# A change to a kernel

A Trainium2 kernel in raw Bass. Each change is traced through the code before it is run; then its result is given, and at the end why.

## The inputs

From the reference program:

~~~python
kernel_name = 'mk_xattn_ffn_d2_seqx_r8_2553f0'
~~~

The reference program's inputs, by name, type and shape:

~~~text
x: float32 [16, 64, 256]
ctx_512: float32 [16, 64, 64]
L0_ffn_router_w: float32 [8, 256]
L0_ffn_gate_w: float32 [8, 512, 256]
L0_ffn_up_w: float32 [8, 512, 256]
L0_ffn_down_w: float32 [8, 256, 512]
L1_xattn_Wq: float32 [2048, 256]
L1_xattn_w_kc_q: float32 [16, 128, 192]
L1_xattn_w_kc_kv: float32 [16, 128, 64]
L1_xattn_W_qr: float32 [16, 192, 64]
L1_xattn_W_kr: float32 [16, 64, 64]
L1_xattn_Wo: float32 [256, 2048]
L1_ffn_weight: float32 [256, 256]
L1_ffn_scale: float32 [256]
L1_ffn_expert_masks: float32 [32, 256, 256]
L1_ffn_router_w: float32 [32, 256]
~~~

## The kernel

This version passes the check below. Parts that the changes do not touch are left out, as marked.

~~~python
from contextlib import ExitStack
import numpy as np
import concourse.bass as bass
from concourse import mybir
F32, F32R, BF16, I32, U32 = mybir.dt.float32, mybir.dt.float32r, mybir.dt.bfloat16, mybir.dt.int32, mybir.dt.uint32
ALU, ACT, AX = mybir.AluOpType, mybir.ActivationFunctionType, mybir.AxisListType
P = 128
NT = 8
H = 256
S = 64
NPAIR = 16
NKV = 8
HD = 8
KVW = 2 * 2 * 4 * S
KV_TILE = KVW + 2 * NKV * 2 * (HD + 1)
EPS = 1e-5
MAGIC = 1.5 * 2.0 ** 23
NE = 8
# ... lines 19 to 21 left out
QMAX = 127.0
NE_D = 32
# ... lines 24 to 29 stand in the diff
QD = 192
NUNIT = 6
# ... lines 32 to 34 left out
SBUF_BASE, SBUF_END = 16512, 229344
C_IOTA, C_ROW, C_TILE, C_KCOS, C_KSIN, C_QCOS = 0, 128, 129, 137, 201, 265
C_W = C_QCOS + 3 * 2 * S
Q_SCALE = float(np.float32(1.0) / np.sqrt(np.float32(HD)))
class Chain:
    def __init__(self, eng, sem):
        self.eng, self.sem, self.base, self.n = eng, sem, 0, 0
# ... lines 42 to 47 left out
        self.base, self.n = self.start + i * per, 0
    def leave(self, trips, per):
        assert self.n == per, (self.n, per)
        self.base, self.n = self.start + trips * per, 0
class Routing:
    def __init__(self, sb, s, n_e, n_blk, choices):
        n = choices * NT
        self.n_e, self.n_blk, self.choices = n_e, n_blk, choices
        self.logits = sb(f"logits{s}", [P, NT, n_e])
        self.top = sb(f"top{s}", [P, NT, 8])
        self.top_i = sb(f"top_i{s}", [P, NT, 8], U32)
        self.top_f = sb(f"top_f{s}", [P, NT, choices])
        self.hot = sb(f"hot{s}", [P, choices, NT, n_e])
        self.hot_b = sb(f"hot_b{s}", [P, NT, n_e], BF16)
        self.base = sb(f"base{s}", [P, NT, n_e])
        self.counts = sb(f"counts{s}", [P, 3, n_e])
        self.counts_i = sb(f"counts_i{s}", [P, 2, n_e], I32)
        self.picked = sb(f"picked{s}", [P, NT, n_e])
        self.pos = sb(f"pos{s}", [P, 3, n])
        self.pos_i = sb(f"pos_i{s}", [P, n], I32)
        self.y_index = sb(f"y_index{s}", [P, n], U32)
        self.at_row = sb(f"at_row{s}", [P, n, P], BF16)
# ... lines 70 to 76 stand in the diff
        def sb(name, shape, dt=F32):
            n = int(np.prod(shape[1:])) * (2 if dt == BF16 else 4)
            at = place[0]
            place[0] = (at + n + 31) // 32 * 32
            places[name] = at
            return nc.alloc_sbuf_tensor_at(name, shape, dt, offset=at)
        def over(name, base, shape, dt):
            return nc.alloc_sbuf_tensor_at(name, shape, dt, offset=places[base])
        def sem(name):
            return ctx.enter_context(nc.semaphore(name))
        bank = [ctx.enter_context(nc.psum_tensor(f"bank{i}", [P, 512], F32)) for i in range(8)]
        X = sb("X", [P, NT, H])
        ctx_sb = sb("ctx_sb", [P, 3 * NT, S])
        ctxn, ctx2 = ctx_sb[:, 0:NT], ctx_sb[:, NT:]
        cst = sb("cst", [P, C_W])
        ident = sb("ident", [P, P], BF16)
        stats = sb("stats", [P, NT, 6])
        mv = sb("mv", [P, NT, 2])
        var = sb("var", [P, NT])
        half_bits = sb("half_bits", [P, NT], I32)
        rstd = sb("rstd", [P, NT])
        root_tmp = sb("root_tmp", [P, 2, NT])
        identf = sb("identf", [P, P])
        ones = sb("ones", [P, P])
        ones_b = sb("ones_b", [P, P], BF16)
        before = sb("before", [P, P], BF16)
# ... lines 103 to 108 stand in the diff
        kvr2 = sb("kvr2", [P, 2 * NT, S])
        kvrT = sb("kvrT", [P, NT * P])
# ... lines 111 to 116 left out
        w_mean = sb("w_mean", [P, NE, 3])
        W = sb("W", [P, NE, 3, 4 * H], BF16)
# ... lines 119 to 125 stand in the diff
        below2 = sb("below2", [P, NBLK, NE])
        block_w = sb("block_w", [P, 2, NBLK])
# ... lines 128 to 146 left out
        place[0] = a_place
        place[0] = a_place
# ... lines 149 to 159 left out
        place[0] = SBUF_END - 2 * 4 * NT * H
        XN = sb("XN", [P, NT, H])
        XNT = sb("XNT", [P, 2, NT * P])
        place[0] = b_place
        f_all = [sb(f"f_all{i}", [P, F_W]) for i in range(2)]
        f_rot = [sb(f"f_rot{i}", [S, R_W]) for i in range(2)]
# ... lines 166 to 212 stand in the diff
        x_loaded = [sem(f"x_loaded{i}") for i in range(NT // 2)]
        kv_loaded = [sem(f"kv_loaded{t}") for t in range(NT)]
# ... lines 215 to 228 left out
        XN_ready, XN_turned, XNT_ready, logits_ready = sem("XN_ready"), sem("XN_turned"), sem("XNT_ready"), sem("logits_ready")
        xs_ready, xq_ready, xrow_ready, xrow_stored = sem("xs_ready"), sem("xq_ready"), sem("xrow_ready"), sem("xrow_stored")
        gap_ready, gate_exp, hot_ready, counted = sem("gap_ready"), sem("gate_exp"), sem("hot_ready"), sem("counted")
        spots_ready, owner_summed, owner_ready = sem("spots_ready"), sem("owner_summed"), sem("owner_ready")
# ... lines 233 to 243 left out
        V_ready, V_done, M_ready, M_done = (sem(n) for n in ("V_ready", "V_done", "M_ready", "M_done"))
        q_ready, roped_ready, keyed, qrT_ready = (sem(n) for n in ("q_ready", "roped_ready", "keyed", "qrT_ready"))
# ... lines 246 to 257 stand in the diff
            return a[:, bass.ds(t, 1), :].rearrange("p a d -> p (a d)")
        def inverse_root(dve, link, lo=0, hi=NT):
            y, v, (a, b) = rstd[:, lo:hi], var[:, lo:hi], (root_tmp[:, i, lo:hi] for i in range(2))
            link(dve.tensor_scalar(half_bits[:, lo:hi], v.bitcast(I32), 1, None, ALU.arith_shift_right))
            link(dve.tensor_scalar(y.bitcast(I32), half_bits[:, lo:hi], -1.0, float(0x5F3759DF), ALU.mult, ALU.add))
            for _ in range(3):
                link(dve.tensor_tensor(a, y, y, ALU.mult))
                link(dve.scalar_tensor_tensor(b, a, -0.5, v, ALU.mult, ALU.mult))
                link(dve.scalar_tensor_tensor(y, b, 1.5, y, ALU.add, ALU.mult))
        def positions(dve, link, R, start, nth, B):
            n = R.choices * NT
            link(dve.tensor_tensor(R.base[:], R.base[:], start[:, None, :].to_broadcast([P, NT, R.n_e]), ALU.add))
            for k in range(R.choices):
                link(dve.tensor_tensor(R.picked[:], R.hot[:, k], R.base[:], ALU.mult))
                link(dve.tensor_reduce(R.pos[:, 0, k * NT:(k + 1) * NT], R.picked[:], AX.X, ALU.add))
            pos, lo, blk = (R.pos[:, i, :] for i in range(3))
            link(dve.tensor_copy(R.pos_i[:], pos))
            link(dve.tensor_scalar(R.pos_i[:], R.pos_i[:], 7, None, ALU.arith_shift_right))
            link(dve.tensor_copy(blk, R.pos_i[:]))
            link(dve.scalar_tensor_tensor(lo, blk, -float(P), pos, ALU.mult, ALU.add))
            link(dve.tensor_copy(R.y_index[:], pos))
            link(dve.tensor_tensor(R.of_block[:, 0], blk[:, :, None].to_broadcast([P, n, R.n_blk]),
                                   cst[:, None, C_IOTA:C_IOTA + R.n_blk].to_broadcast([P, n, R.n_blk]), ALU.is_equal))
            for k in range(R.choices):
                c = slice(k * NT, (k + 1) * NT)
                dve.tensor_tensor(R.of_block[:, 1, c], R.of_block[:, 0, c],
                                  cst[:, C_TILE:C_TILE + NT, None].to_broadcast([P, NT, R.n_blk]), ALU.mult)
            dve.tensor_scalar(R.of_block[:, 2], R.of_block[:, 0], cst[:, C_ROW:C_ROW + 1], None, ALU.mult)
            dve.tensor_tensor(R.at_row[:], lo[:, :, None].to_broadcast([P, n, P]),
# ... lines 287 to 302 stand in the diff
            for c in range(n):
                for part in (1, 2):
                    mm = pe.matmul(B[:, 0:R.n_blk], R.at_row[:, c, :], R.of_block[:, part, c, :],
                                   start=c == 0 and part == 1, stop=c == n - 1 and part == 2)
            mm.then_inc(owner_summed, 1)
        def best(dve, link, R):
            for t in range(NT):
                ins = dve.max(R.top[:, t, :], R.logits[:, t, :])
            link(ins)
            for t in range(NT):
                ins = dve.max_index(R.top_i[:, t, :], R.top[:, t, :], R.logits[:, t, :])
            link(ins)
        def mark(dve, link, R):
            link(dve.tensor_copy(R.top_f[:], R.top_i[:, :, 0:R.choices]))
            for k in range(R.choices):
                link(dve.tensor_tensor(R.hot[:, k], R.top_f[:, :, k:k + 1].to_broadcast([P, NT, R.n_e]),
                                       cst[:, None, C_IOTA:C_IOTA + R.n_e].to_broadcast([P, NT, R.n_e]), ALU.is_equal))
        @block.sync
        def _(sp):
# ... lines 322 to 344 left out
            def load_fold(u):
                sp.dma_start(f_all[u % 2][:], fold_in[u]).then_inc(f_loaded[u % 2], 16)
                sp.dma_start(f_rot[u % 2][:], rot_in[u]).then_inc(f_loaded[u % 2], 16)
            sp.wait_ge(raw_used, NE)
            for par in range(2):
                load_fold(par)
            sp.wait_ge(xrow_ready, 1)
            sp.dma_start(x_rows.rearrange("(t p) d -> p t d", p=P), xrow[:].bitcast(U32)).then_inc(xrow_stored, 16)
            for par in range(2):
                sp.sem_inc(y_stored[par], 16)
            with sp.Fori(0, NBLK // 2) as i:
                for par in range(2):
# ... lines 357 to 379 stand in the diff
            link(pool.memset(identf[:], 0.0))
            pool.affine_select(out=identf[:], in_=identf[:], compare_op=ALU.not_equal, fill=1.0, base=0,
                               pattern=[[-1, P]], channel_multiplier=1).then_inc(consts_built, 1)
            pool.memset(ones[:], 1.0).then_inc(consts_built, 1)
# ... lines 384 to 386 left out
            pool.memset(ones_b[:], 1.0).then_inc(bconsts_built, 1)
# ... lines 388 to 409 left out
            pool.wait_ge(owner_ready, 1)
            for j in range(NBLK):
# ... lines 412 to 414 left out
                pool.indirect_dma_start(out=xg[j % 4][:].bitcast(U32), out_offset=None, in_=x_rows,
                                        in_offset=bass.IndirectOffsetOnAxis(ap=RB.owner[:, j:j + 1], axis=0)).then_inc(gathered[j % 4], 16)
            for par in range(2):
                pool.wait_ge(y_stored[par], 16 * (NBLK // 2) + 16)
            for t in range(NT):
                for k in range(2):
# ... lines 421 to 435 stand in the diff
            pe.wait_ge(consts_built, 3)
            def keys(t, kvl, bb, kvhalf):
                at = (bb * 2 + kvhalf) * 4 * S
                return kv[32 * kvl:32 * kvl + 32, t, at:at + 4 * S]
            def values(t, bb, head):
                at = KVW + (bb * NKV + head) * 2 * (HD + 1)
# ... lines 442 to 535 left out
            for h in range(NT // 2):
# ... lines 537 to 540 left out
                mm.then_inc(XN_turned, 1)
            pe.wait_ge(r_ready, 1)
            for t in range(NT):
                pe.wait_ge(XNT_ready, t // 2 + 1)
                for k in range(2):
                    mm = pe.matmul(bank[3][:, 64 + t * NE:64 + (t + 1) * NE], XNT[:, k, t * P:(t + 1) * P], rT[:, k, :],
# ... lines 547 to 553 stand in the diff
            pe.sem_inc(h_turned, 2)
            def turn_rows(j, q, r):
# ... lines 556 to 714 left out
            rotated(NU - 1, 1)
            turn_probs(NU - 2)
# ... lines 717 to 792 stand in the diff
                return pe.value_load(pair_ei[0:1, bass.ds(g, 1)], min_val=0, max_val=(1 << E_BITS * PACK) - 1)
            with pe.Fori(0, NPAIR_D // 8) as i:
                packs = [experts_of(8 // PACK * i + g) for g in range(8 // PACK)]
                for r in range(8):
                    e = (packs[r // PACK] >> (E_BITS * (r % PACK))) & (NE_D - 1)
                    j = 8 * i + r
                    pe.wait_ge(pT_ready, j + 1)
# ... lines 800 to 806 stand in the diff
            def queries(t):
                act.wait_ge(q_turned, t + 1)
                act.activation(qT[t % 2][:].rearrange("p k n -> p (k n)"), bank[7][:, 0:2 * P], ACT.Copy).then_inc(qT_ready, 1)
            def exp(t, kvl):
# ... lines 811 to 813 left out
                act.activation(pnat[kvl][:], bank[kvl][:], ACT.Exp).then_inc(probs_ready, 1)
# ... lines 815 to 957 left out
            probs(NU - 2)
            contexts(NU - 2)
# ... lines 960 to 976 stand in the diff
            act.wait_ge(pairs_ready, 1)
            act.wait_ge(dgT_ready, NT)
            def blocks_of(g):
                return act.value_load(pair_bi[0:1, bass.ds(g, 1)], min_val=0, max_val=(1 << B_BITS * PACK) - 1)
            with act.Fori(0, NPAIR_D // 8) as i:
                packs = [blocks_of(8 // PACK * i + g) for g in range(8 // PACK)]
                for r in range(8):
                    b = (packs[r // PACK] >> (B_BITS * (r % PACK))) & (NT - 1)
                    act.wait_ge(z_ready, 8 * i + r + 1)
                    act.activation(pT_d[r % 4][:], dgT[:, bass.ds(b, 1), :].rearrange("p a n -> p (a n)"), ACT.Copy).then_inc(pT_ready, 1)
        @block.vector
        def _(dve):
# ... lines 989 to 991 left out
            def statistics(tiles):
                for t in tiles:
                    ins = dve.bn_stats(stats[:, t, :], X[:, t, :])
                link(ins)
# ... lines 996 to 1093 left out
            def normalise():
                aggregate()
                for t in range(NT):
                    ins = dve.tensor_scalar(XN[:, t, :], X[:, t, :], mv[:, t, 0:1], rstd[:, t:t + 1], ALU.subtract, ALU.mult)
                ins.then_inc(XN_ready, 1)
# ... lines 1099 to 1205 left out
            for t in range(NT):
                dve.wait_ge(y_back[t], 32)
                link(dve.scalar_tensor_tensor(X[:, t, :], yg[:, t, 0, :], gate[:, 0, t:t + 1], X[:, t, :], ALU.mult, ALU.add))
                dve.scalar_tensor_tensor(X[:, t, :], yg[:, t, 1, :], gate[:, 1, t:t + 1], X[:, t, :],
                                         ALU.mult, ALU.add).then_inc(x2_ready, 1)
# ... lines 1211 to 1213 left out
            for h in range(NT // 2):
                dve.wait_ge(XNT_ready, NT // 2 + h + 1)
                dve.tensor_tensor(XNT_lo[:, :, 2 * h * P:2 * (h + 1) * P], bank[h][:].rearrange("p (k n) -> p k n", k=2),
                                  XNT_hi[:, :, 2 * h * P:2 * (h + 1) * P].bitcast(F32), ALU.subtract).then_inc(XNT_split, 1)
# ... lines 1218 to 1223 stand in the diff
                less_max(u - 1, 0)
                rope(u, 4)
# ... lines 1226 to 1235 left out
            pair(NU - 1)
            for h in range(2):
# ... lines 1238 to 1292 stand in the diff
            link(dve.tensor_tensor(col(6), col(4), col(3), ALU.subtract))
            link(dve.scalar_tensor_tensor(col(6), col(6), 1.0, col(5), ALU.add, ALU.mult))
            dve.sem_inc(ecol_ready, 1)
# ... lines 1296 to 1298 left out
            dve.wait_ge(ecol_summed, 2)
# ... lines 1300 to 1305 left out
            dve.scalar_tensor_tensor(pair_hot[:, 1, :], iota[0:NE_D], col(8), pair_hot[:, 0, :], ALU.is_lt, ALU.mult).then_inc(ecol_ready, 1)
            dve.wait_ge(ecol_summed, 3)
# ... lines 1308 to 1331 stand in the diff
                packs = [blocks_of(8 // PACK * i + g) for g in range(8 // PACK)]
# ... lines 1333 to 1339 stand in the diff
def constants():
    c = np.zeros((P, C_W), np.float32)
# ... lines 1342 to 1365 left out
    return np.repeat(one, S, axis=1).view(np.float32)
def context_rows(c):
    c = np.asarray(c)
    rows = c.reshape(NT, P, S).transpose(1, 0, 2)
    per_half = np.tile(c.transpose(1, 0, 2), (2, 1, 1))
    return np.concatenate([rows, per_half], axis=1).reshape(P, 3 * NT * S)
# ... lines 1372 to 1381 left out
def expert_weights(gate_w, up_w, down_w):
# ... lines 1383 to 1388 stand in the diff
def rotation_weights(w_qr, w_kr):
    qr = np.asarray(w_qr).reshape(NU, 2, 2, QD // 2, S).transpose(0, 4, 1, 2, 3)
    both = np.stack([qr, qr[:, :, :, ::-1]], axis=2).reshape(NU, S, 4 * QD)
    return np.concatenate([both, np.asarray(w_kr).reshape(NU, P, S).transpose(0, 2, 1)], axis=2)
LAYOUTS = {
# ... lines 1394 to 1400 stand in the diff
    from concourse.bass_utils import run_bass_kernel_spmd
# ... lines 1402 to 1408 stand in the diff
    arrays, args = {}, []
    for name, shape in LAYOUTS.items():
# ... lines 1411 to 1417 left out
~~~

## The check

Each version is built for the chip and then run in the instruction-level simulator with its race detector on. The run must end, and the outputs must be finite and agree with the reference within bounds. A version can fail by a data race, a semaphore race, a deadlock, NaN or inf, wrong values, a read of memory that it has not written, or a refusal by the build. The simulator fills memory that was never written with NaN and refuses most reads of bytes that still belong to an earlier tile.

## Change 1, to the kernel above

~~~diff
--- before.py
+++ after.py
@@ -24,6 +24,9 @@
 PACK = 4
 E_BITS, B_BITS = 5, 3
 NPAIR_D = 40
+PAY = 2 * H + 1
+MASKS_EARLY = ((17, 20), (20, 23), (23, 26), (26, 29), (29, 32))
+MASKS_LATE = ((0, 4), (4, 8), (8, 12), (12, 17))
 NH = 16
 NU = NH // 2
 KD = 128
@@ -70,7 +73,7 @@
         self.of_block = sb(f"of_block{s}", [P, 3, n, n_blk], BF16)
         self.owner = sb(f"owner{s}", [P, n_blk], U32)
 def build(nc, x, ctx_in, cst_in, sel_in, kv_in, router_w, ffn_w, fold_in, rot_in,
-          weight, scale, masks, router_d, out):
+          weight_t, scale, masks_t, router_dt, out):
     with ExitStack() as ctx:
         places = {}
         place = [SBUF_BASE]
@@ -103,6 +106,7 @@
         before_e = sb("before_e", [NE_D, NE_D])
         row_max = sb("row_max", [P, 4, NT])
         mask_m = sb("mask_m", [P, 2 * P])
+        gate = sb("gate", [P, 2, NT])
         kvr_place = place[0]
         kvr = sb("kvr", [P, NT, 2, S])
         rot = sb("rot", [P, 2 * NT, S])
@@ -119,7 +123,6 @@
         r_raw = sb("r_raw", [NE, H])
         rT = sb("rT", [P, 2, NE])
         RB = Routing(sb, "_b", NE, NBLK, 2)
-        gate = sb("gate", [P, 2, NT])
         below = sb("below", [P, NBLK, NE])
         block_e = sb("block_e", [P, NBLK])
         block_ei = sb("block_ei", [P, NBLK], U32)
@@ -166,47 +169,68 @@
         def fold_part(i, lo, n):
             return f_all[i][:, lo:lo + 2 * n].rearrange("p (h n) -> p h n", h=2)
         f_wq, f_kcq, f_wo, f_kv = ([fold_part(i, lo, n) for i in range(2)] for lo, n in ((0, H), (2 * H, QD), (2 * H + 2 * QD, H), (4 * H + 2 * QD, S)))
-        AW_lo = [sb(f"AW_lo{i}", [P, 2, 2 * QD], F32R) for i in range(2)]
-        MW = [sb(f"MW{i}", [P, 2, 2 * P]) for i in range(2)]
-        roped = [sb(f"roped{i}", [P, 2, 512]) for i in range(NUNIT)]
+        VW = sb("VW", [P, NU, H])
+        ctxT = sb("ctxT", [P, NU, NT * P])
         XNT_hi = sb("XNT_hi", [P, 2, NT * P], F32R)
         XNT_lo = over("XNT_lo", "XNT", [P, 2, NT * P], F32R)
         qrT = sb("qrT", [P, NT * P])
         prob = sb("prob", [P, NT, 2, S])
         probT = sb("probT", [P, NT * P])
         s_stat = sb("s_stat", [P, 2, 3, NT])
+        WE = sb("WE", [P, NE_D, 2 * H])
+        WE_k = WE[:].rearrange("p e (k o) -> p e k o", k=2)
         c_last, place[0] = place[0], kvr_place
         AW_hi = [sb(f"AW_hi{i}", [P, 2, 2 * QD], F32R) for i in range(2)]
+        place[0] = places["WE"]
+        AW_lo = [sb(f"AW_lo{i}", [P, 2, 2 * QD], F32R) for i in range(2)]
+        MW = [sb(f"MW{i}", [P, 2, 2 * P]) for i in range(2)]
+        roped = [sb(f"roped{i}", [P, 2, 512]) for i in range(NUNIT)]
+        assert place[0] <= places["WE"] + MASKS_EARLY[0][0] * 2 * H * 4
         place[0] = c_last
-        VW = sb("VW", [P, NU, H])
-        ctxT = sb("ctxT", [P, NU, NT * P])
-        c_end = place[0]
+        w_raw = sb("w_raw", [P, 2, H])
+        wT = sb("wT", [P, 2 * H])
+        o_scale = sb("o_scale", [P, H])
+        rdT = sb("rdT", [P, 2, NE_D])
+        rd_c = sb("rd_c", [P, 2, NE_D])
+        xT = [sb(f"xT{i}", [P, 2 * P]) for i in range(2)]
+        pair_v = sb("pair_v", [NE_D, 4, P])
+        pT_d = [sb(f"pT_d{i}", [P, 2 * P]) for i in range(2)]
+        assert place[0] <= SBUF_END - 2 * 4 * NT * H
         place[0] = b_place
-        WE = sb("WE", [P, NE_D, 2, H])
-        assert place[0] <= c_last
-        RD = Routing(sb, "_d", NE_D, NT, 1)
-        l_exp = sb("l_exp", [P, NT, NE_D])
-        top_w = sb("top_w", [P, 2, NT])
+        pay = sb("pay", [P, NT, PAY])
+        assert place[0] <= places["VW"]
+        place[0] = places["VW"]
+        dg = sb("dg", [P, NT, PAY])
+        assert place[0] <= places["XNT_hi"]
+        place[0] = places["XN"]
+        l_d = sb("l_d", [P, NT, NE_D])
+        top_d = sb("top_d", [P, NT, 8])
+        top_i_d = sb("top_i_d", [P, NT, 8], U32)
+        hot_d = sb("hot_d", [P, NT, NE_D], BF16)
+        base_d = sb("base_d", [P, NT, NE_D])
+        picked_d = sb("picked_d", [P, NT, NE_D])
+        counts_d = sb("counts_d", [P, 3, NE_D])
+        slot_d = sb("slot_d", [P, NT])
+        slot_u = sb("slot_u", [P, NT], U32)
         ecol = sb("ecol", [NE_D, 10])
         ecol_i = sb("ecol_i", [NE_D, 2], I32)
         pair_hot = sb("pair_hot", [NE_D, 2, NPAIR_D])
-        pair_v = sb("pair_v", [NE_D, 4, P])
         pairs = sb("pairs", [P, 8, NPAIR_D])
         packed = sb("packed", [P, 2, NPAIR_D // PACK])
         pair_ei = sb("pair_ei", [P, NPAIR_D // PACK], U32)
         pair_bi = sb("pair_bi", [P, NPAIR_D // PACK], U32)
-        dg = sb("dg", [P, NT, 2 * H])
+        less_mean = sb("less_mean", [P, NT])
+        less_top = sb("less_top", [P, NT])
+        l_sum = sb("l_sum", [P, NT])
+        top_w = sb("top_w", [P, NT])
+        row_scale = sb("row_scale", [P, 2, NT])
+        l_exp = sb("l_exp", [P, NT, NE_D])
+        assert place[0] <= places["XNT"]
+        place[0] = places["XNT"]
         dgT = sb("dgT", [P, NT, 2 * P])
-        pT_d = [sb(f"pT_d{i}", [P, 2 * P]) for i in range(4)]
-        place[0] = max(place[0], c_end)
-        m_raw = [sb(f"m_raw{i}", [P, 4, 2, H]) for i in range(4)]
-        w_raw = sb("w_raw", [P, 2, H])
-        wT = sb("wT", [P, 2, H])
-        rdT = sb("rdT", [P, 2, NE_D])
-        o_scale = sb("o_scale", [P, 2])
-        rd_raw = sb("rd_raw", [NE_D, H])
-        assert place[0] <= SBUF_END - 2 * 4 * NT * H
-        n_rows = nc.dram_tensor("n_rows", (NT * P, 2 * H), F32).ap()
+        pT_d += xT
+        assert place[0] <= SBUF_END
+        x_sorted = nc.dram_tensor("x_sorted", (NT * P, PAY), F32).ap()
         x_rows = nc.dram_tensor("x_rows", (NT * P, XROW // 2), U32).ap()
         y_rows = nc.dram_tensor("y_rows", (NBLK * P, H), F32).ap()
         ctx_loaded, cst_loaded, out_stored = sem("ctx_loaded"), sem("cst_loaded"), sem("out_stored")
@@ -246,12 +270,15 @@
         s_ready, s_less, s_exp, prob_ready = (sem(n) for n in ("s_ready", "s_less", "s_exp", "prob_ready"))
         prob_turned, probT_ready, c_ready, ctxT_ready = (sem(n) for n in ("prob_turned", "probT_ready", "c_ready", "ctxT_ready"))
         o_ready, x3_ready, pe_waited = sem("o_ready"), sem("x3_ready"), sem("pe_waited")
-        m_loaded = [sem(f"m_loaded{i}") for i in range(4)]
-        d_loaded, w_scaled_d, w_turned_d, rdT_ready = (sem(n) for n in ("d_loaded", "w_scaled_d", "w_turned_d", "rdT_ready"))
-        m_turned, WE_ready, n_stored, less_ready, l_exp_ready = (sem(n) for n in ("m_turned", "WE_ready", "n_stored", "less_ready", "l_exp_ready"))
-        top_w_ready, XW_ready, pairs_ready, ecol_ready, ecol_summed = (
-            sem(n) for n in ("top_w_ready", "XW_ready", "pairs_ready", "ecol_ready", "ecol_summed"))
-        d_gathered = [sem(f"d_gathered{i}") for i in range(NT)]
+        m_loaded = [sem(f"m_loaded{i}") for i in range(3)]
+        d_loaded, wT_ready, WE_ready = (sem(n) for n in ("d_loaded", "wT_ready", "WE_ready"))
+        rd_summed, rd_ready, x3_turned, xT_ready = (sem(n) for n in ("rd_summed", "rd_ready", "x3_turned", "xT_ready"))
+        l_ready, l_copied, hot_d_ready, counted_d = (sem(n) for n in ("l_ready", "l_copied", "hot_d_ready", "counted_d"))
+        slots_ready, scales_ready, XN_d_ready, l_summed, top_w_ready = (
+            sem(n) for n in ("slots_ready", "scales_ready", "XN_d_ready", "l_summed", "top_w_ready"))
+        pairs_ready, ecol_ready, ecol_summed = (sem(n) for n in ("pairs_ready", "ecol_ready", "ecol_summed"))
+        sorted_stored = sem("sorted_stored")
+        dg_loaded = [sem(f"dg_loaded{i}") for i in range(2)]
         dg_turned, dgT_ready, pT_ready, z_ready, z_added = (sem(n) for n in ("dg_turned", "dgT_ready", "pT_ready", "z_ready", "z_added"))
         block = ctx.enter_context(nc.Block())
         def row(a, t):
@@ -287,16 +314,16 @@
                               cst[:, None, C_IOTA:C_IOTA + P].to_broadcast([P, n, P]), ALU.is_equal).then_inc(spots_ready, 1)
             dve.wait_ge(owner_summed, nth)
             dve.tensor_copy(R.owner[:], B[:, 0:R.n_blk]).then_inc(owner_ready, 1)
-        def count(pe, R, B):
-            hot = R.hot_b[:].rearrange("p t e -> p (t e)")
-            n = NT * R.n_e
+        def count(pe, hot_of, n_e, B, done):
+            hot = hot_of[:].rearrange("p t e -> p (t e)")
+            n = NT * n_e
             for back in range(NT):
-                pe.matmul(B[:, back * R.n_e:n], (ones_b if back else before)[:], hot[:, 0:n - back * R.n_e],
+                pe.matmul(B[:, back * n_e:n], (ones_b if back else before)[:], hot[:, 0:n - back * n_e],
                           start=back == 0, stop=back == NT - 1, skip_group_check=True)
             for t in range(NT):
-                mm = pe.matmul(B[:, n:n + R.n_e], ones_b[:], hot[:, t * R.n_e:(t + 1) * R.n_e],
+                mm = pe.matmul(B[:, n:n + n_e], ones_b[:], hot[:, t * n_e:(t + 1) * n_e],
                                start=t == 0, stop=t == NT - 1, skip_group_check=True)
-            mm.then_inc(counted, 1)
+            mm.then_inc(done, 1)
         def sort(pe, R, B, nth):
             pe.wait_ge(spots_ready, nth)
             n = R.choices * NT
@@ -357,23 +384,21 @@
                     sp.wait_ge(y_copied, 2 * i + par + 2)
                     sp.dma_start(y_rows[bass.ds((2 * i + par) * P, P), :], y[par][:]).then_inc(y_stored[par], 16)
             sp.wait_ge(x2_ready, NT)
-            for c, (dst, src) in enumerate(((w_raw, weight.rearrange("(c p) i -> p c i", p=P)), (o_scale, scale), (rd_raw, router_d))):
-                sp.dma_start(dst[:], src).then_inc(d_loaded, 16)
+            for dst, src in ((w_raw[:].rearrange("p k o -> p (k o)"), weight_t), (o_scale[:], scale), (rdT[:].rearrange("p k e -> p (k e)"), router_dt)):
+                sp.dma_start(dst, src).then_inc(d_loaded, 16)
+            def load_masks(part, lo, hi):
+                sp.dma_start(WE[:, lo:hi], masks_t[lo:hi].rearrange("e p n -> p e n")).then_inc(m_loaded[part], 16)
             for u in range(2, NU):
                 sp.wait_ge(M_ready, u - 1)
                 load_fold(u)
-            def load_masks(g):
-                sp.dma_start(m_raw[g % 4][:], masks[4 * g:4 * g + 4].rearrange("e (c p) i -> p e c i", p=P)).then_inc(m_loaded[g % 4], 16)
-            for g in range(4):
-                load_masks(g)
-            for g in range(4, 8):
-                sp.wait_ge(m_turned, 4 * (g - 3) + 4)
-                load_masks(g)
-            rows = n_rows.rearrange("(t p) d -> p t d", p=P)
-            sp.wait_ge(x3_ready, NT)
-            sp.dma_start(rows[:, :, H:], X[:]).then_inc(n_stored, 16)
-            sp.wait_ge(XW_ready, NT)
-            sp.dma_start(rows[:, :, 0:H], XN[:]).then_inc(n_stored, 16)
+                if u - 2 < len(MASKS_EARLY):
+                    load_masks(0, *MASKS_EARLY[u - 2])
+            sp.wait_ge(keyed, 2 * NU + 2)
+            for n, (lo, hi) in enumerate(MASKS_LATE):
+                load_masks(1 + n // 2, lo, hi)
+            sp.wait_ge(sorted_stored, 16 * NT)
+            for g in range(2):
+                sp.dma_start(dg[:, 4 * g:4 * g + 4, :], x_sorted.rearrange("(b p) d -> p b d", p=P)[:, 4 * g:4 * g + 4, :]).then_inc(dg_loaded[g], 16)
         @block.gpsimd
         def _(pool):
             link = Chain(pool, pool_chain)
@@ -421,15 +446,23 @@
                     c = k * NT + t
                     pool.indirect_dma_start(out=yg[:, t, k, :], out_offset=None, in_=y_rows,
                                             in_offset=bass.IndirectOffsetOnAxis(ap=RB.y_index[:, c:c + 1], axis=0)).then_inc(y_back[t], 16)
-            pool.wait_ge(n_stored, 32)
-            pool.wait_ge(owner_ready, 2)
+            pool.wait_ge(wT_ready, 1)
+            for n, (lo, hi) in enumerate(MASKS_EARLY + MASKS_LATE):
+                late = n - len(MASKS_EARLY)
+                if late < 0:
+                    pool.wait_ge(m_loaded[0], 16 * len(MASKS_EARLY))
+                else:
+                    pool.wait_ge(m_loaded[1 + late // 2], 32)
+                pool.tensor_tensor(WE[:, lo:hi], WE[:, lo:hi], wT[:, None, :].to_broadcast([P, hi - lo, 2 * H]), ALU.mult).then_inc(WE_ready, 1)
+            pool.wait_ge(slots_ready, 1)
+            for t in range(NT):
+                pool.wait_ge(XN_d_ready, t + 1)
+                pool.indirect_dma_start(out=x_sorted, out_offset=bass.IndirectOffsetOnAxis(ap=slot_u[:, t:t + 1], axis=0),
+                                        in_=pay[:, t, :], in_offset=None).then_inc(sorted_stored, 16)
             for b in range(NT):
-                pool.indirect_dma_start(out=dg[:, b, :], out_offset=None, in_=n_rows,
-                                        in_offset=bass.IndirectOffsetOnAxis(ap=RD.owner[:, b:b + 1], axis=0)).then_inc(d_gathered[b], 16)
-            pool.wait_ge(z_added, NPAIR_D + 4)
-            for b in range(NT):
-                pool.indirect_dma_start(out=out, out_offset=bass.IndirectOffsetOnAxis(ap=RD.owner[:, b:b + 1], axis=0),
-                                        in_=dg[:, b, H:], in_offset=None).then_inc(out_stored, 16)
+                pool.wait_ge(z_added, b + NE_D + 4)
+                pool.indirect_dma_start(out=out, out_offset=bass.IndirectOffsetOnAxis(ap=dg[:, b, 2 * H:].bitcast(U32), axis=0),
+                                        in_=dg[:, b, H:2 * H], in_offset=None).then_inc(out_stored, 16)
             pool.wait_ge(out_stored, 16 * NT)
         @block.tensor
         def _(pe):
@@ -547,7 +580,7 @@
                                    start=k == 0, stop=k == 1)
             mm.then_inc(logits_ready, 1)
             pe.wait_ge(hot_ready, 1)
-            count(pe, RB, bank[4])
+            count(pe, RB.hot_b, NE, bank[4], counted)
             sort(pe, RB, bank[5], 1)
             pe.wait_ge(block_e_ready, 1)
             pe.wait_ge(owner_ready, 1)
@@ -717,76 +750,68 @@
             pe.wait_ge(s_less, 2 * (NU - 1) + 4)
             scores(NU - 1, last=True)
             contexts(NU - 2)
+            def project_out(t, lo, hi):
+                if t >= 4:
+                    pe.wait_ge(x3_ready, t - 3)
+                for u in range(lo, hi):
+                    mm = pe.matmul(bank[t % 4][:, 0:H], ctxT[:, u, t * P:(t + 1) * P], VW[:, u, :], start=u == 0, stop=u == NU - 1)
+                if hi == NU:
+                    mm.then_inc(o_ready, 1)
+            def turn_x3(t):
+                pe.wait_ge(x3_ready, t + 1)
+                if t >= 2:
+                    pe.wait_ge(xT_ready, t - 1)
+                for k in range(2):
+                    mm = pe.transpose(bank[4 + t % 2][:, k * P:(k + 1) * P], pay[:, t, H + k * P:H + (k + 1) * P], identf[:])
+                mm.then_inc(x3_turned, 1)
+            def route(t):
+                pe.wait_ge(xT_ready, t + 1)
+                pe.wait_ge(rd_ready, 1)
+                if t >= 2:
+                    pe.wait_ge(l_copied, t - 1)
+                for k in range(2):
+                    mm = pe.matmul(bank[6 + t % 2][:, 0:NE_D], xT[t % 2][:, k * P:(k + 1) * P], rd_c[:, k, :], start=k == 0, stop=k == 1)
+                mm.then_inc(l_ready, 1)
+            pe.wait_ge(ctxT_ready, 2 * NU - 2)
+            project_out(0, 0, NU - 2)
+            project_out(1, 0, NU - 2)
             turn_probs(NU - 1)
+            project_out(2, 0, NU - 2)
             contexts(NU - 1)
+            project_out(3, 0, NU - 2)
             pe.wait_ge(ctxT_ready, 2 * NU + 2)
-            pe.wait_ge(w_scaled_d, 1)
-            for c in range(2):
-                for k in range(2):
-                    mm = pe.transpose(bank[4][:, k * H + c * P:k * H + (c + 1) * P], w_raw[:, c, k * P:(k + 1) * P], identf[:])
+            pe.wait_ge(d_loaded, 48)
             for k in range(2):
-                mm = pe.transpose(bank[5][:, k * NE_D:(k + 1) * NE_D], rd_raw[:, k * P:(k + 1) * P], identf[0:NE_D, 0:NE_D])
-            mm.then_inc(w_turned_d, 1)
-            pe.sem_inc(m_turned, 4)
-            pe.wait_ge(rdT_ready, 1)
-            def turn_masks(e, slot, rounds):
-                pe.wait_ge(m_loaded[slot // 4], 16 * rounds)
-                pe.wait_ge(WE_ready, e + 1)
-                for c in range(2):
-                    for k in range(2):
-                        mm = pe.transpose(bank[4 + slot % 4][:, k * H + c * P:k * H + (c + 1) * P],
-                                          m_raw[slot // 4][:, slot % 4, c, k * P:(k + 1) * P], identf[:])
-                mm.then_inc(m_turned, 1)
-            for t in range(NT):
-                for u in range(NU):
-                    mm = pe.matmul(bank[t // 2][:, (t % 2) * H:(t % 2 + 1) * H], ctxT[:, u, t * P:(t + 1) * P], VW[:, u, :],
-                                   start=u == 0, stop=u == NU - 1)
-                if t % 2:
-                    mm.then_inc(o_ready, 1)
-                for e in (2 * t, 2 * t + 1):
-                    turn_masks(e, e, 1)
-            for e in range(4):
-                turn_masks(16 + e, e, 2)
-            pe.wait_ge(XN_ready, 3)
-            for h in range(NT // 2):
-                for k in range(2):
-                    for t in range(2):
-                        mm = pe.transpose(bank[h][:, (2 * k + t) * P:(2 * k + t + 1) * P],
-                                          XN[:, 2 * h + t, k * P:(k + 1) * P], identf[:])
-                mm.then_inc(XN_turned, 1)
-            for e in range(4, 8):
-                turn_masks(16 + e, e, 2)
-            for t in range(NT):
-                pe.wait_ge(XNT_ready, NT + t // 2 + 1)
-                for k in range(2):
-                    mm = pe.matmul(bank[0][:, t * NE_D:(t + 1) * NE_D], XNT[:, k, t * P:(t + 1) * P], rdT[:, k, :],
-                                   start=k == 0, stop=k == 1)
-            mm.then_inc(logits_ready, 1)
-            pe.wait_ge(hot_ready, 2)
-            for t in range(NT):
-                pe.matmul(bank[3][0:NE_D, 0:1], RD.hot_b[:, t, :], ones_b[:, 0:1], start=t == 0, stop=t == NT - 1)
-            count(pe, RD, bank[1])
+                mm = pe.matmul(bank[7][:, 0:NE_D], ones[:], rdT[:, k, :], start=k == 0, stop=k == 1)
+            mm.then_inc(rd_summed, 1)
+            for t in range(NT):
+                project_out(t, NU - 2 if t < 4 else 0, NU)
+                if t >= 1:
+                    turn_x3(t - 1)
+                if t >= 2:
+                    route(t - 2)
+            turn_x3(NT - 1)
+            route(NT - 2)
+            route(NT - 1)
+            pe.wait_ge(hot_d_ready, 1)
+            for t in range(NT):
+                pe.matmul(bank[3][0:NE_D, 0:1], hot_d[:, t, :], ones_b[:, 0:1], start=t == 0, stop=t == NT - 1)
+            count(pe, hot_d, NE_D, bank[7], counted_d)
             for i in range(2):
-                if i:
-                    sort(pe, RD, bank[2], 2)
                 pe.wait_ge(ecol_ready, i + 1)
                 pe.matmul(bank[3][0:NE_D, i + 1:i + 2], before_e[:], ecol[:, 6 * i:6 * i + 1], start=True, stop=True).then_inc(ecol_summed, 1)
             pe.wait_ge(ecol_ready, 3)
             for v in range(4):
                 mm = pe.matmul(bank[3][:, 64 + v * NPAIR_D:64 + (v + 1) * NPAIR_D], pair_v[:, v, :], pair_hot[:, 1, :], start=True, stop=True)
             mm.then_inc(ecol_summed, 1)
-            for e in range(8, 16):
-                turn_masks(16 + e, e, 2)
-                if e == 11:
-                    pe.wait_ge(owner_ready, 2)
-                    for b in range(NT):
-                        pe.wait_ge(d_gathered[b], 16)
-                        if b >= 2:
-                            pe.wait_ge(dgT_ready, b - 1)
-                        for k in range(2):
-                            mm = pe.transpose(bank[b % 2][:, k * P:(k + 1) * P], dg[:, b, k * P:(k + 1) * P], identf[:])
-                        mm.then_inc(dg_turned, 1)
-            pe.wait_ge(WE_ready, NE_D + 4)
+            for b in range(NT):
+                pe.wait_ge(dg_loaded[b // 4], 16)
+                if b >= 2:
+                    pe.wait_ge(dgT_ready, b - 1)
+                for k in range(2):
+                    mm = pe.transpose(bank[b % 2][:, k * P:(k + 1) * P], dg[:, b, k * P:(k + 1) * P], identf[:])
+                mm.then_inc(dg_turned, 1)
+            pe.wait_ge(WE_ready, len(MASKS_EARLY) + len(MASKS_LATE))
             pe.wait_ge(pairs_ready, 1)
             pe.sem_inc(z_ready, 4)
             def experts_of(g):
@@ -800,7 +825,7 @@
                     pe.wait_ge(z_added, j + 1)
                     for k in range(2):
                         mm = pe.matmul(bank[4 + r % 4][:, 0:H], pT_d[r % 4][:, k * P:(k + 1) * P],
-                                       WE[:, bass.ds(e, 1), k, :].rearrange("p a o -> p (a o)"), start=k == 0, stop=k == 1)
+                                       WE_k[:, bass.ds(e, 1), k, :].rearrange("p a o -> p (a o)"), start=k == 0, stop=k == 1)
                     mm.then_inc(z_ready, 1)
         @block.scalar
         def _(act):
@@ -960,17 +985,26 @@
             exps(NU - 1)
             probs(NU - 1)
             contexts(NU - 1)
-            act.wait_ge(w_turned_d, 1)
-            act.activation(rdT[:].rearrange("p k e -> p (k e)"), bank[5][:, 0:2 * NE_D], ACT.Copy).then_inc(rdT_ready, 1)
-            for h in range(NT // 2):
-                act.wait_ge(XN_turned, NT + h + 1)
-                act.activation(XNT[:, :, 2 * h * P:2 * (h + 1) * P], bank[h][:].rearrange("p (k n) -> p k n", k=2),
-                               ACT.Copy).then_inc(XNT_ready, 1)
-            act.wait_ge(less_ready, 1)
-            act.activation(l_exp[:], l_exp[:], ACT.Exp).then_inc(l_exp_ready, 1)
-            act.wait_ge(top_w_ready, 1)
-            for t in range(NT):
-                act.activation(XN[:, t, :], XN[:, t, :], ACT.Copy, scale=top_w[:, 1, t:t + 1]).then_inc(XW_ready, 1)
+            def copy_logits(t):
+                act.wait_ge(l_ready, t + 1)
+                act.activation(l_d[:, t, :], bank[6 + t % 2][:, 0:NE_D], ACT.Copy).then_inc(l_copied, 1)
+            for t in range(NT):
+                act.wait_ge(x3_turned, t + 1)
+                if t >= 2:
+                    act.wait_ge(l_ready, t - 1)
+                act.activation(xT[t % 2][:], bank[4 + t % 2][:, 0:2 * P], ACT.Copy).then_inc(xT_ready, 1)
+                if t >= 1:
+                    copy_logits(t - 1)
+            copy_logits(NT - 1)
+            for batch, tiles in enumerate((range(6), range(6, NT))):
+                act.wait_ge(scales_ready, batch + 1)
+                for t in tiles:
+                    act.activation(l_exp[:, t, :], l_d[:, t, :], ACT.Exp, scale=rstd[:, t:t + 1], bias=less_top[:, t:t + 1],
+                                   accum_out=l_sum[:, t:t + 1]).then_inc(l_summed, 1)
+                act.wait_ge(top_w_ready, batch + 1)
+                for t in tiles:
+                    act.activation(pay[:, t, 0:H], pay[:, t, H:2 * H], ACT.Identity, scale=row_scale[:, 0, t:t + 1],
+                                   bias=row_scale[:, 1, t:t + 1]).then_inc(XN_d_ready, 1)
             for b in range(NT):
                 act.wait_ge(dg_turned, b + 1)
                 act.activation(dgT[:, b, :], bank[b % 2][:, 0:2 * P], ACT.Copy).then_inc(dgT_ready, 1)
@@ -1218,6 +1252,12 @@
             for n in range(NUNIT):
                 rope(0, n)
             fold(1, 1)
+            dve.wait_ge(d_loaded, 48)
+            link(dve.tensor_scalar(w_raw[:], w_raw[:], 2.0, MAGIC, ALU.mult, ALU.add))
+            link(dve.tensor_scalar(w_raw[:], w_raw[:], MAGIC, 1.0, ALU.subtract, ALU.min))
+            link(dve.tensor_scalar(w_raw[:], w_raw[:], -1.0, None, ALU.max))
+            dve.tensor_tensor(wT[:].rearrange("p (k o) -> p k o", k=2), w_raw[:], o_scale[:, None, :].to_broadcast([P, 2, H]),
+                              ALU.mult).then_inc(wT_ready, 1)
             def pair(u):
                 for n in range(4):
                     rope(u, n)
@@ -1238,55 +1278,61 @@
                 less_max(NU - 1, h)
             for h in range(2):
                 by_sum(NU - 1, h)
-            dve.wait_ge(d_loaded, 48)
-            link(dve.tensor_scalar(w_raw[:], w_raw[:], 2.0, MAGIC, ALU.mult, ALU.add))
-            link(dve.tensor_scalar(w_raw[:], w_raw[:], MAGIC, 1.0, ALU.subtract, ALU.min))
-            link(dve.tensor_scalar(w_raw[:], w_raw[:], -1.0, None, ALU.max))
-            dve.tensor_tensor(w_raw[:], w_raw[:], o_scale[:, :, None].to_broadcast([P, 2, H]), ALU.mult).then_inc(w_scaled_d, 1)
-            dve.wait_ge(w_turned_d, 1)
-            link(dve.tensor_copy(wT[:].rearrange("p k o -> p (k o)"), bank[4][:]))
-            dve.sem_inc(WE_ready, 4)
-            def mask(e, r):
-                dve.wait_ge(m_turned, e + 5)
-                dve.tensor_tensor(WE[:, bass.ds(e, 1)].rearrange("p a k o -> p (a k o)"), bank[4 + r][:],
-                                  wT[:].rearrange("p k o -> p (k o)"), ALU.mult).then_inc(WE_ready, 1)
-            for h in range(NT // 2):
-                for r in range(2):
-                    mask(4 * h + r, r)
-                dve.wait_ge(o_ready, h + 1)
-                for t in range(2):
-                    dve.tensor_tensor(X[:, 2 * h + t, :], X[:, 2 * h + t, :], bank[h][:, t * H:(t + 1) * H], ALU.add).then_inc(x3_ready, 1)
-                dve.wait_ge(x3_ready, 2 * h + 2)
-                statistics((2 * h, 2 * h + 1))
-                for r in range(2, 4):
-                    mask(4 * h + r, r)
-            normalise()
-            for e in range(8):
-                mask(NE_D // 2 + e, e % 4)
-            dve.wait_ge(logits_ready, 2)
-            link(dve.tensor_copy(RD.logits[:].rearrange("p t e -> p (t e)"), bank[0][:, 0:NT * NE_D]))
-            best(dve, link, RD)
-            dve.tensor_tensor(l_exp[:], RD.logits[:], RD.top[:, :, 0:1].to_broadcast([P, NT, NE_D]), ALU.subtract).then_inc(less_ready, 1)
-            mark(dve, link, RD)
-            dve.tensor_copy(RD.hot_b[:], RD.hot[:, 0]).then_inc(hot_ready, 1)
-            dve.wait_ge(l_exp_ready, 1)
-            link(dve.tensor_reduce(top_w[:, 0, :], l_exp[:], AX.X, ALU.add))
-            dve.reciprocal(top_w[:, 1, :], top_w[:, 0, :]).then_inc(top_w_ready, 1)
-            dve.wait_ge(counted, 2)
+            dve.wait_ge(M_ready, NU)
+            dve.tensor_scalar(pay[:, :, 2 * H].bitcast(U32), cst[:, C_TILE:C_TILE + NT], cst[:, C_ROW:C_ROW + 1], None, ALU.add)
+            dve.wait_ge(rd_summed, 1)
+            dve.scalar_tensor_tensor(rd_c[:], bank[7][:, None, 0:NE_D].to_broadcast([P, 2, NE_D]), -1.0 / H, rdT[:],
+                                     ALU.mult, ALU.add).then_inc(rd_ready, 1)
+            def best_d(t):
+                dve.wait_ge(l_copied, t + 1)
+                link(dve.max(top_d[:, t, :], l_d[:, t, :]))
+                return dve.max_index(top_i_d[:, t, :], top_d[:, t, :], l_d[:, t, :])
+            def scales(lo, hi):
+                for t in range(lo, hi):
+                    ins = dve.bn_aggr(mv[:, t, :], stats[:, t, :])
+                link(ins)
+                link(dve.tensor_scalar(var[:, lo:hi], mv[:, lo:hi, 1], EPS, None, ALU.add))
+                inverse_root(dve, link, lo, hi)
+                dve.scalar_tensor_tensor(less_mean[:, lo:hi], mv[:, lo:hi, 0], -1.0, rstd[:, lo:hi], ALU.mult, ALU.mult)
+                dve.scalar_tensor_tensor(less_top[:, lo:hi], top_d[:, lo:hi, 0], -1.0, rstd[:, lo:hi], ALU.mult, ALU.mult).then_inc(scales_ready, 1)
+            def weights(lo, hi):
+                dve.wait_ge(l_summed, hi)
+                link(dve.reciprocal(top_w[:, lo:hi], l_sum[:, lo:hi]))
+                dve.tensor_tensor(row_scale[:, 0, lo:hi], rstd[:, lo:hi], top_w[:, lo:hi], ALU.mult)
+                dve.tensor_tensor(row_scale[:, 1, lo:hi], less_mean[:, lo:hi], top_w[:, lo:hi], ALU.mult).then_inc(top_w_ready, 1)
             def col(n, m=1):
                 return ecol[:, n:n + m]
+            for t in range(NT):
+                dve.wait_ge(o_ready, t + 1)
+                dve.tensor_tensor(pay[:, t, H:2 * H], X[:, t, :], bank[t % 4][:, 0:H], ALU.add).then_inc(x3_ready, 1)
+                dve.wait_ge(x3_ready, t + 1)
+                dve.bn_stats(stats[:, t, :], pay[:, t, H:2 * H])
+                if t >= 2:
+                    link(best_d(t - 2))
+            scales(0, 6)
+            best_d(NT - 2)
+            link(best_d(NT - 1))
+            dve.tensor_tensor(hot_d[:], top_i_d[:, :, 0:1].to_broadcast([P, NT, NE_D]),
+                              cst[:, None, C_IOTA:C_IOTA + NE_D].to_broadcast([P, NT, NE_D]), ALU.is_equal).then_inc(hot_d_ready, 1)
+            dve.wait_ge(counted_d, 1)
+            n_tok, end, start = (counts_d[:, i, :] for i in range(3))
             dve.tensor_copy(col(0), bank[3][0:NE_D, 0:1]).then_inc(ecol_ready, 1)
-            link(dve.tensor_copy(RD.base[:].rearrange("p t e -> p (t e)"), bank[1][:, 0:NT * NE_D]))
-            n_tok, end, start = (RD.counts[:, i, :] for i in range(3))
-            link(dve.tensor_copy(n_tok, bank[1][:, NT * NE_D:NT * NE_D + NE_D]))
+            link(dve.tensor_copy(n_tok, bank[7][:, NT * NE_D:NT * NE_D + NE_D]))
             link(dve.tensor_tensor_scan(end, ones[:, 0:NE_D], n_tok, 0.0, ALU.mult, ALU.add))
             link(dve.tensor_tensor(start, end, n_tok, ALU.subtract))
-            positions(dve, link, RD, start, 2, bank[2])
+            link(dve.tensor_tensor(base_d[:], bank[7][:, 0:NT * NE_D].rearrange("p (t e) -> p t e", e=NE_D),
+                                   start[:, None, :].to_broadcast([P, NT, NE_D]), ALU.add))
+            link(dve.tensor_tensor(picked_d[:], hot_d[:], base_d[:], ALU.mult))
+            link(dve.tensor_reduce(slot_d[:], picked_d[:], AX.X, ALU.add))
+            dve.tensor_copy(slot_u[:], slot_d[:]).then_inc(slots_ready, 1)
+            weights(0, 6)
+            scales(6, NT)
             dve.wait_ge(ecol_summed, 1)
             link(dve.tensor_copy(col(1), bank[3][0:NE_D, 1:2]))
             link(dve.tensor_tensor(col(2), col(1), col(0), ALU.add))
             link(dve.tensor_copy(ecol_i[:, 0:1], col(1)))
             link(dve.tensor_scalar(ecol_i[:, 1:2], col(2), -1.0, None, ALU.add))
+            weights(6, NT)
             link(dve.tensor_scalar(ecol_i[:], ecol_i[:], 7, None, ALU.arith_shift_right))
             link(dve.tensor_copy(col(3, 2), ecol_i[:]))
             link(dve.tensor_scalar(col(5), col(0), 1.0, None, ALU.min))
@@ -1308,24 +1354,22 @@
             link(dve.tensor_copy(pairs[:, 0:4, :].rearrange("p v j -> p (v j)"), bank[3][:, 64:64 + 4 * NPAIR_D]))
             blk, lo, hi, expert, row_p, mask_lo, mask_d, block = (pairs[:, i, :] for i in range(8))
             link(dve.tensor_tensor(blk, blk, iota, ALU.add))
+            link(dve.tensor_scalar(block, blk, 0.0, float(NT - 1), ALU.max, ALU.min))
+            for half, (value, bits, out_i) in enumerate(((expert, E_BITS, pair_ei), (block, B_BITS, pair_bi))):
+                of = value.rearrange("p (g r) -> p g r", r=PACK)
+                total = of[:, :, 0]
+                for r in range(1, PACK):
+                    into = packed[:, half, :] if r < PACK - 1 else out_i[:]
+                    link(dve.scalar_tensor_tensor(into, of[:, :, r], float(1 << bits * r), total, ALU.mult, ALU.add))
+                    total = into
+            dve.sem_inc(pairs_ready, 1)
             link(dve.tensor_scalar(row_p, blk, float(P), cst[:, C_ROW:C_ROW + 1], ALU.mult, ALU.add))
             link(dve.tensor_tensor(mask_lo, row_p, lo, ALU.is_ge))
             link(dve.tensor_tensor(mask_d, row_p, hi, ALU.is_lt))
             link(dve.tensor_tensor(mask_d, mask_d, mask_lo, ALU.mult))
-            link(dve.tensor_scalar(block, blk, 0.0, float(NT - 1), ALU.max, ALU.min))
-            for half, (value, bits, out) in enumerate(((expert, E_BITS, pair_ei), (block, B_BITS, pair_bi))):
-                of = value.rearrange("p (g r) -> p g r", r=PACK)
-                total = of[:, :, 0]
-                for r in range(1, PACK):
-                    into = packed[:, half, :] if r < PACK - 1 else out[:]
-                    link(dve.scalar_tensor_tensor(into, of[:, :, r], float(1 << bits * r), total, ALU.mult, ALU.add))
-                    total = into
-            dve.sem_inc(pairs_ready, 1)
-            for e in range(3 * NE_D // 4, NE_D):
-                mask(e, e % 4)
             dve.sem_inc(z_added, 4)
-            for b in range(NT):
-                dve.wait_ge(d_gathered[b], 16)
+            for g in range(2):
+                dve.wait_ge(dg_loaded[g], 16)
             def blocks_of(g):
                 return dve.value_load(pair_bi[0:1, bass.ds(g, 1)], min_val=0, max_val=(1 << B_BITS * PACK) - 1)
             with dve.Fori(0, NPAIR_D // 8) as i:
@@ -1333,7 +1377,7 @@
                 for r in range(8):
                     b = (packs[r // PACK] >> (B_BITS * (r % PACK))) & (NT - 1)
                     j = 8 * i + r
-                    at = dg[:, bass.ds(b, 1), H:].rearrange("p a o -> p (a o)")
+                    at = dg[:, bass.ds(b, 1), H:2 * H].rearrange("p a o -> p (a o)")
                     dve.wait_ge(z_ready, j + 5)
                     dve.wait_ge(z_added, j + 4)
                     dve.scalar_tensor_tensor(at, bank[4 + r % 4][:, 0:H], mask_d[:, bass.ds(j, 1)], at, ALU.mult, ALU.add).then_inc(z_added, 1)
@@ -1383,6 +1427,11 @@
     parts = [np.asarray(w).reshape(NE, n, -1, P).transpose(0, 3, 2, 1).reshape(NE, P, 4 * H)
              for w, n in ((gate_w, FF), (up_w, FF), (down_w, H))]
     return np.stack(parts, axis=2)
+def rows_by_input(w):
+    w = np.asarray(w)
+    n = w.shape[-2]
+    w = np.moveaxis(w.reshape(w.shape[:-1] + (2, P)), (-1, -2), (-3, -2))
+    return w.reshape(w.shape[:-3] + (P, 2 * n))
 def fold_weights(wq, w_kc_q, w_kc_kv, wo):
     by_head = (np.asarray(wq).reshape(NH, KD, H), np.asarray(w_kc_q), np.asarray(wo).reshape(H, NH, KD).transpose(1, 2, 0), np.asarray(w_kc_kv))
     return np.concatenate([w.reshape(NU, 2, KD, -1).transpose(0, 2, 1, 3).reshape(NU, KD, -1) for w in by_head], axis=2)
@@ -1394,7 +1443,7 @@
     "x": (NT * P, H), "ctx_512": (P, 3 * NT * S), "constants": (P, C_W), "selector": (96, 1024), "keys_values": (NT, P, KV_TILE),
     "L0_ffn_router_w": (NE, H), "L0_ffn_w": (NE, P, 12 * H),
     "L1_xattn_fold": (NU, P, F_W), "L1_xattn_rot": (NU, S, R_W),
-    "L1_ffn_weight": (H, H), "L1_ffn_scale": (P, 2), "L1_ffn_expert_masks": (NE_D, H, H), "L1_ffn_router_w": (NE_D, H),
+    "L1_ffn_weight": (P, 2 * H), "L1_ffn_scale": (P, H), "L1_ffn_expert_masks": (NE_D, P, 2 * H), "L1_ffn_router_w": (P, 2 * NE_D),
 }
 def kernel(**inputs):
     import concourse.bacc as bacc
@@ -1402,7 +1451,9 @@
     inputs = dict(inputs, constants=constants(), selector=selector(), keys_values=keys_and_values(inputs["ctx_512"]))
     inputs["ctx_512"] = context_rows(inputs["ctx_512"])
     inputs["L0_ffn_w"] = expert_weights(*(inputs[f"L0_ffn_{n}_w"] for n in ("gate", "up", "down")))
-    inputs["L1_ffn_scale"] = np.asarray(inputs["L1_ffn_scale"]).reshape(2, P).T
+    inputs["L1_ffn_scale"] = np.tile(np.asarray(inputs["L1_ffn_scale"]).reshape(1, H), (P, 1))
+    for name in ("L1_ffn_weight", "L1_ffn_expert_masks", "L1_ffn_router_w"):
+        inputs[name] = rows_by_input(inputs[name])
     inputs["L1_xattn_fold"] = fold_weights(*(inputs[f"L1_xattn_{n}"] for n in ("Wq", "w_kc_q", "w_kc_kv", "Wo")))
     inputs["L1_xattn_rot"] = rotation_weights(inputs["L1_xattn_W_qr"], inputs["L1_xattn_W_kr"])
     nc = bacc.Bacc("TRN2", target_bir_lowering=False, num_devices=1)
~~~

### Trace

Step 1. Hunks in order.
- Constants: adds `PAY = 513`, `MASKS_EARLY` (experts 17..31, five parts) and `MASKS_LATE` (0..16, four parts).
- `build` arguments are renamed; `gate` moves ahead of `kvr_place`.
- SBUF: `VW`, `ctxT` go low and `WE` high. `AW_lo`, `MW`, `roped` lie over the head of `WE`, `pay` over `f_all`/`f_rot`, `dg` over `VW`/`ctxT`, small tiles over `XN`, `dgT` over `XNT`; `pT_d += xT`.
- New semaphores; `count` takes its tile and semaphore as arguments.
- SP: loads transposed weights and masks, then `dg` from `x_sorted`.
- Pool: multiplies masks, scatters `pay`, scatters the output per block.
- PE: split `project_out` (banks 0-3), `turn_x3` (4,5), `route` (6,7), counts in 7, dg transposes in 0,1.
- ACT: `xT`, logits, exp, scaled rows. DVE: `wT`, `rd_c`, `scales`, `weights`, slots, pairs.
- Host: `rows_by_input`, tiled scale.

Step 2. Does the overlay in `WE` fit? `AW_lo` 2·3072 = 6144, `MW` 2·2048 = 4096, `roped` 6·4096 = 24576: 34816 bytes. The assert allows 17·2048 = 34816. Equal, and early masks start exactly there.

Step 3. Other overlays. `pay` is 8·513·4 = 16416; `f_all` plus `f_rot` is 12288 + 7168 = 19456. `dg`, 16416, fits in 8192 + 32768. The tiles at `XN`: 4480 up to `counts_d`, 6464 through `pair_bi`, 7680 with `l_exp`, below 8192. `dgT` is 8192, from 221152 to 229344, exactly `SBUF_END`. The total under `SBUF_END - 16384` depends on `b_place`, whose line is left out. From `b_place` the new end is 146624 + 11776 = 158400 bytes, so `b_place` may be at most 54560; printed tiles reach 53408 after `kvrT`. The sum cannot be closed.

Step 4. Are old readers finished? `pay` column 512 is written after `wait_ge(M_ready, NU)`; `load_fold(u)` overwrites unit u-2 after `M_ready` u-1, so NU frees the last unit. `dg` loads wait for `sorted_stored` 128, behind every `x3_ready` and so behind every `o_ready`. Late masks wait for `keyed` 2·NU+2; its increments are left out, though `ctxT_ready` has the same final form.

Step 5. Masks. `m_loaded[0]` gets 5·16 and Pool waits for 80; the other two get 32 each and are waited at 32. No partial count of shared DMAs is used. Nine `WE_ready` increments match PE's wait for 9. Layout: `rows_by_input` gives [p,k,o] = w[o,k·128+p], and `wT` is scaled along o, as the product needs.

Step 6. Can the tile loop jam? PE t=2: finish tile 2, `turn_x3(1)` (x3 2), `route(0)` (xT 1). ACT at 1 copies xT1, then waits for `l_ready` 1. DVE at 2 then gets `l_copied` 1. At t=7: `project_out` waits for x3 4, `turn_x3(6)` for x3 7, `route(5)` for xT 6; DVE's wait for `l_copied` 6 follows. Tails `turn_x3(7)`, `route(6)`, `route(7)` need only x3 8 and copies already due. It drains.

Step 7. PSUM reuse. Tile t≥4 waits for `x3_ready` t-3, the read of tile t-4. Banks 4,5 wait for `xT_ready` t-1; banks 6,7 for `l_copied` t-1. `route` waits for `rd_ready`, so DVE has left bank 7 before tile 1. The first six u terms of banks 0 and 1 stay open across `turn_probs` and `contexts`, those of bank 2 across `contexts`; per the Trainium skill's PSUM page another first matmul in the same bank and quadrant would clear their bits. The banks of those helpers are left out, so nothing is concluded.

Step 8. Arithmetic. `rd_c` = w - sum/H, so logits are (x-mean)·w before rstd; exp uses scale rstd and bias -top·rstd; the row is x·rstd·p - mean·rstd·p. `scales(0, 6)` comes after `best_d(5)` at t=7. `weights(0,6)` waits for six sums, ACT's second batch for `scales_ready` 2, which DVE gives afterwards. These are sound.

Step 9. `pT_d[2]`, `pT_d[3]` are `xT`: ACT's `copy_logits(7)` waited for `l_ready` 8, so PE has read both. Closed.

Step 10. Does the output scatter wait long enough? Before: `wait_ge(z_added, NPAIR_D + 4)` = 44. Now: `wait_ge(z_added, b + NE_D + 4)`. DVE gives 4, then one per pair; pairs j < 32+b are done at that value. Real pairs in blocks up to b number at most 32+b, so b=0 at 36 and b=3 at 39 are good as to real pairs.

Step 11. What of b=7? The wait is 7+32+4 = 43, so j=0..38 are done. The loop is `Fori(0, NPAIR_D // 8)` with 8 trips inside: j=39 also runs. At most 39 pairs are real, so its hot column is zero and `blk` = 0 + iota = 39; `ALU.max, ALU.min` clamps `block` to 7. Its instruction still writes `at` = `dg[:, 7, H:2H]`, masked by zero, and only then raises `z_added` to 44.

Step 12. Could another edge order it? j=39 waits for `z_ready` 44 and `z_added` 43, neither coming from Pool. Pool's scatter of `dg[:, 7, H:2 * H]` may start at 43. The only later Pool wait is `out_stored`. A DVE write and a DMA read of the same bytes are unordered; values stay equal, yet the access pair remains. The old 44 had closed it.

Step 13. Remaining: the index column `dg[:, b, 2H:]` is not touched by the pairs, and `slot_u` and column 512 precede `slots_ready` on DVE.

Step 14. Weighing: the unordered pair at j=39 against the last output scatter follows from printed lines on any input. The open points (`b_place`, helper banks, `keyed`) are unseen and weaker. The doubt is whether the detector credits Pool with the 44th increment if it has already arrived. The forecast is a data race on `dg` block 7.

Verdict before the run: it fails with a data race (chance of passing: 36 in 100).

### Result

The version failed with a data race.

~~~text
RaceCondition: Single-core race (core 0)
WRITE(dg_192) without proper synchronization with prior op READ(dg_192) that updates out_stored to 128, but this WRITE only waited on out_stored >= 0. The prior op is SDMA packets on SWDGE queue 0 (qPoolDynamic) engines 0,1,2,3,4,5,6,7,8,9,10,11,12,13,14,15 (#55 on engine 0).
Prior Instruction I-619 :  PL DMACopy out=[dt.float32@out_0_dram_set:[[256, 1024], [1, 256]]] in=[dt.float32@dg_192_set+3847:[[4104, 128], [1, 256]], dt.uint32@dg_192_set+4103:[[4104, 128], [1, 1]], R[Pool_last_index_617]] queue=qPoolDynamic mode=Copy oob_is_err=True cce_op=AluOpType.bypass single_packet=False ant_dge_precooked=False  update:S[out_stored]+=16
Current Instruction I-6034 : DVE TensorScalarPtr out=[dt.float32@dg_192_set:R[DVE_tmp_6032][[4104, 128], [1, 256]]] in=[dt.float32@bank7_set:[[512, 128], [1, 256]], dt.float32@pairs_205_set:R[DVE_tmp_6039][[320, 128], [1, 1]], dt.float32@dg_192_set:R[DVE_tmp_6032][[4104, 128], [1, 256]]] op0=AluOpType.mult reverse0=False op1=AluOpType.add reverse1=False apply_transpose=False is_tensor_scalar_addr=False is_scalar_tensor_tensor=True is_tensor_tensor_scan=False negate_second_output=False  update:S[z_added]++1
~~~

## Trying a fix

Steps 10 to 12 found this. `out_stored` 128 is 16 * 8, so I-619 is Pool's scatter for b=7, released at `z_added` 43; I-6034, the masked DVE update of `dg_192` from `bank7`, is pair j=39. The b=7 scatter must wait for 44.

~~~diff
--- before.py
+++ after.py
@@ -461,5 +461,5 @@
                                         in_=pay[:, t, :], in_offset=None).then_inc(sorted_stored, 16)
             for b in range(NT):
-                pool.wait_ge(z_added, b + NE_D + 4)
+                pool.wait_ge(z_added, (NPAIR_D if b == NT - 1 else b + NE_D) + 4)
                 pool.indirect_dma_start(out=out, out_offset=bass.IndirectOffsetOnAxis(ap=dg[:, b, 2 * H:].bitcast(U32), axis=0),
                                         in_=dg[:, b, H:2 * H], in_offset=None).then_inc(out_stored, 16)
~~~

Block 7 now waits for 4 + 40 = 44, after every write including the padding pairs, which all clamp to block 7. Blocks 0 to 6 keep their early release, enough for their at most 32 + b real pairs. DVE supplies 44 without waiting for Pool's output scatters, so no deadlock arises. The reported write is the last of the pair loop, so little can hide behind it except wrong output values from left-out lines or the new layouts. Chance of passing: 91 in 100.

The patched version passed the check.

The run confirms that 44 for b = 7 orders the pair, and that no other fault the check can find lay behind it; the patched version was not run on a chip. The patch cures the missing order. It gives up only the overlap of block 7's scatter with pair j = 39, and blocks 0 to 6 keep their early release. That padding pairs clamp to block 7 rests partly on left-out lines that fill `pair_hot`.

## Why change 1 failed

The message gives the fault: a DMA read of `dg` and a later DVE write of the same bytes had no order between them, since the write waited on nothing that the read raises. Either order would do; the patch makes the read wait for the write. Before the change, `pool.wait_ge(z_added, NPAIR_D + 4)` stood ahead of all the scatters, so the whole pair loop had ended. The padding mask is likely zero, so the write puts back the same number and likely only the checker objects; nothing was run on a chip.

The trace in hindsight. The forecast before the first run was right. Steps 11 and 12 decided it and hold. The recounts of 34816, 16416, 158400 and 53408 bytes hold too, as do the semaphore counts.

Step 3 left `b_place` open, step 4 the increments of `keyed`, step 7 the banks of the left-out helpers. The build and the pass of the patched version, which leaves all three as they were, settle them for the simulator. Step 14's doubt, whether the detector would credit Pool with the 44th increment if it has already arrived, did not come up: in the report the scatter's read is the prior op and the write of j = 39 the current one, so that increment had not arrived. Step 11's zero column rests partly on left-out pair lines, so step 14 says too much when it lets the fault at j = 39 follow from printed lines on any input.

To carry over. When one wait for a whole loop is split into per-block waits, count the padding trips too, and find which block their clamped index rewrites; a write masked to zero still needs ordering against a DMA that reads those bytes.
